# A change to a kernel

A Trainium2 kernel in raw Bass. Each change is traced through the code before it is run; then its result is given, and at the end why.

## The inputs

From the reference program:

~~~python
kernel_name = 'mk_xattn_seq_d2_seqx_r4_9bab84'
~~~

The reference program's inputs, by name, type and shape:

~~~text
x: float32 [8, 256, 256]
ctx_768: float32 [8, 77, 192]
mask_BxS2_if1: int32 [8, 77]
L0_xattn_ln1_g: float32 [4, 256]
L0_xattn_ln1_b: float32 [4, 256]
L0_xattn_w_qkv: float32 [4, 256, 3072]
L0_xattn_w_sa_o: float32 [4, 1024, 256]
L0_xattn_b_sa_o: float32 [4, 256]
L0_xattn_ln2_g: float32 [4, 256]
L0_xattn_ln2_b: float32 [4, 256]
L0_xattn_w_q: float32 [4, 256, 1024]
L0_xattn_w_kv: float32 [4, 192, 2048]
L0_xattn_w_ca_o: float32 [4, 1024, 256]
L0_xattn_b_ca_o: float32 [4, 256]
L0_xattn_ln3_g: float32 [4, 256]
L0_xattn_ln3_b: float32 [4, 256]
L0_xattn_w_ff1: float32 [4, 256, 1024]
L0_xattn_b_ff1: float32 [4, 1024]
L0_xattn_w_ff2: float32 [4, 1024, 256]
L0_xattn_b_ff2: float32 [4, 256]
L1_xattn_Wq: float32 [256, 2048]
L1_xattn_Wk: float32 [192, 2048]
L1_xattn_Wv: float32 [192, 2048]
L1_xattn_Wo: float32 [2048, 256]
L1_xattn_gamma: float32 [256]
L1_xattn_beta: float32 [256]
~~~

## The kernel

This version passes the check below. Parts that the changes do not touch are left out, as marked.

~~~python
from contextlib import ExitStack
import concourse.bass as bass
from concourse import mybir
F32 = mybir.dt.float32
F32R = mybir.dt.float32r
I32 = mybir.dt.int32
ALU = mybir.AluOpType
ACT = mybir.ActivationFunctionType
AX = mybir.AxisListType
P = 128
L = 4
B = 8
S = 256
C = 256
H = 16
D = 64
KC = 77
KP = 78
HF = 8
EPS = 1e-5
SCALE = D ** -0.5
SCALE_F = 256 ** -0.5
NPAIR = H // 2
CH = 1024
NA_LOW, NB, NC, NA_HIGH = 4, 8, 4, 4
PER_LAYER = NA_LOW + NB + NC + NA_HIGH
NSTREAM = NA_HIGH + L * PER_LAYER
NCHUNK = NSTREAM + 12
CW = B * KP
QK_USES = NPAIR * B
LAYER_USES = 2 * QK_USES + B
# ... lines 32 to 38 stand in the diff
K_REST = {(0, 1): 2, (0, 3): 3, (0, 7): 1, (1, 1): 4, (1, 3): 5, (1, 7): 6, (2, 1): 7}
K_LAST = 7
def b_bank_uses():
    n, of = 3, {"near": 1, ("k", 0): 2}
    for b in range(B):
        for p in range(NPAIR):
            if p % 2 == 0:
                of["v", b, p // 2] = n
                n += 1
            if (b, p) in K_REST:
                of["k", K_REST[b, p]] = n
                n += 1
            if p == 5:
                of["ln", b] = n
                n += 1
    return of, n - 1
B_USE_OF, B_VUSES = b_bank_uses()
LAYER_VUSES = A_VUSES * B + B_VUSES
O_AT = 0
QK_AT = [4 * CH, 6 * CH, 7 * CH, 3 * CH]
V_AT = [5 * CH, 5 * CH + 512, 2 * CH, 2 * CH + 512]
LOW_ORDER = [0, 2, 3, 1]
LOW_HI = ({0: (0, 1), 5: (6, 7)}, {})
LOW_HI_END = ({1: (2, 3), 3: (4, 5)}, {0: (2, 3), 2: (4, 5), 4: (6, 7)})
LOW_LO = ({2: (2,), 4: (4,)}, {1: (2,), 3: (4,), 5: (6,)})
LOW_LO_END = ({0: (0, 1), 2: (3,), 4: (5,), 5: (6, 7)}, {1: (3,), 3: (5,), 5: (7,)})
A_PIECES = {0: (0,), 1: (1,), 3: (2,), 4: (3,)}
A_PIECES_FIRST = {7: (1,)}
A_PIECES_FIRST_END = {6: (0,), 7: (2, 3)}
def build(nc, x, ctx_t, mask, wts, par, rows, rows_f, out):
    with ExitStack() as ctx:
        def sb(name, shape, dt=F32):
            return ctx.enter_context(nc.sbuf_tensor(name, shape, dt))
        def sem(name):
            return ctx.enter_context(nc.semaphore(name))
        w0h, w0l = sb("w0h", [P, 8 * CH], F32R), sb("w0l", [P, 8 * CH], F32R)
        w1h, w1l = sb("w1h", [P, 8 * CH], F32R), sb("w1l", [P, 8 * CH], F32R)
        staged = sb("staged", [P, CH])
        xres = sb("xres", [P, B + 1, 2, C])
        norm = sb("norm", [P, 2, C])
        htr = norm
        hTh, hTl = sb("hTh", [P, 2, S], F32R), sb("hTl", [P, 2, S], F32R)
        prob = sb("prob", [P, 2, 512])
        with nc.sbuf_tensor("landed", [P, 6 * CH], F32) as landed:
            pass
        qkh, qkl = sb("qkh", [P, 2, 512], F32R), sb("qkl", [P, 2, 512], F32R)
        vhl = sb("vhl", [P, 2, 2, 4, 128], F32R)
        pth, ptl = sb("pth", [P, 2, 512], F32R), sb("ptl", [P, 2, 512], F32R)
        part = sb("part", [P, S])
        otr = sb("otr", [P, 2, S])
        oth, otl = sb("oth", [P, 2, S], F32R), sb("otl", [P, 2, S], F32R)
        cTh, cTl = sb("cTh", [P, 2, CW], F32R), sb("cTl", [P, 2, CW], F32R)
        kbk = sb("kbk", [P, 2, 4 * KP], F32R)
        brow = sb("brow", [P, 3, C])
        pk = sb("pk", [P, 16])
        pn = sb("pn", [P, 4])
        ident = sb("ident", [P, P])
        stats = sb("stats", [P, 2, 6])
        mv = sb("mv", [P, 2, 2])
        vare = sb("vare", [P, 2])
        rstd = sb("rstd", [P, 2])
        half = sb("half", [P, 2])
        ones = sb("ones", [P, 1])
        eps = sb("eps", [P, 1])
        pace = sb("pace", [P, 1])
        warm = sb("warm", [P, 1])
        nmax = sb("nmax", [P, 2, 4])
        nbias = sb("nbias", [P, 2, 4])
        psums = sb("psums", [P, 2, 4])
        rsum = sb("rsum", [P, 2, 4])
        sc = [ctx.enter_context(nc.psum_tensor(f"sc{i}", [P, 512], F32)) for i in range(2)]
        pt = [ctx.enter_context(nc.psum_tensor(f"pt{i}", [P, 512], F32)) for i in range(2)]
        pv = [ctx.enter_context(nc.psum_tensor(f"pv{i}", [P, 512], F32)) for i in range(2)]
        pj = ctx.enter_context(nc.psum_tensor("pj", [P, 512], F32))
        po = ctx.enter_context(nc.psum_tensor("po", [P, 512], F32))
        def f(ap):
            return ap.bitcast(F32)
        x_in = sem("x_in")
        par_in = sem("par_in")
        pn_in = sem("pn_in")
# ... lines 119 to 153 left out
        a_pv = sem("a_pv")
        a_pc = sem("a_pc")
        a_ot = sem("a_ot")
# ... lines 157 to 264 left out
        def ln_rstd(pool, n):
            pool.wait_ge(ln_mv, n + 1)
            pool.tensor_tensor(vare[:, :], mv[:, :, 1], eps[:, :].to_broadcast([P, 2]), ALU.add).then_inc(ln_ve, 1)
# ... lines 268 to 276 left out
        def ln_turn(pe, use, n, bank=pj, full=pj_full, free=pj_free):
# ... lines 278 to 284 left out
        def ln_raw(dve, st, use, bank=pj, full=pj_full, hi=pj_hi, free=pj_free):
            dve.wait_ge(full, use)
            gb = pk[:, (st - 1) * 4:st * 4] if st else pn[:, :]
            for c in range(2):
                dve.tensor_scalar(htr[:, c, :], bank[:, c * S:(c + 1) * S], gb[:, c:c + 1],
                                  gb[:, 2 + c:3 + c], ALU.mult, ALU.add).then_inc((hi, free)[c], 1)
# ... lines 291 to 296 left out
        def ln_hi(act, use, free=pj_free):
# ... lines 298 to 333 left out
                last.then_inc(w_lo, 1)
        def high_half(i):
            at = 4 * CH + i * 512
            return staged[:, i % 2 * 512:i % 2 * 512 + 512], cols(W0, at, at + 512)
        def high_hi(act, l, i):
            src, (hi, lo) = high_half(i)
            if i % 2 == 0:
                act.wait_ge(stg_in, (l * PER_LAYER + PER_LAYER + i // 2 - 2) * 16)
            act.activation(hi, src, ACT.Copy).then_inc(w_hi, 1)
        def high_lo(pool, l, i):
            src, (hi, lo) = high_half(i)
            pool.wait_ge(w_hi, (l * PER_LAYER + PER_LAYER) * 2 + i + 1)
            last = pool.tensor_tensor(lo, src, f(hi), ALU.subtract)
            if i % 2:
                last.then_inc(w_lo, 1)
        def low_half(i):
            at = LOW_ORDER[i // 2] * CH + i % 2 * 512
            return staged[:, i % 2 * 512:i % 2 * 512 + 512], cols(W0, at, at + 512)
        def low_hi(act, l, i):
            src, (hi, lo) = low_half(i)
            if i % 2 == 0:
                act.wait_ge(stg_in, (l * PER_LAYER + NA_HIGH + i // 2 - 2) * 16)
            act.activation(hi, src, ACT.Copy).then_inc(w_hi, 1)
        def low_lo(pool, l, i):
            src, (hi, lo) = low_half(i)
            pool.wait_ge(w_hi, (l * PER_LAYER + NA_HIGH) * 2 + i + 1)
            last = pool.tensor_tensor(lo, src, f(hi), ALU.subtract)
            if i % 2:
                last.then_inc(w_lo, 1)
        def a_qk_pe(pe, i, use, ln):
            pe.wait_ge(pj_free, use - 1 + GIVEN)
            pe.wait_ge(ln_hT, ln + GIVEN)
            at = QK_AT[i // 2] + (i % 2) * 512
            for qk in range(2):
                for c in range(2):
                    w = at + qk * 256 + c * P
                    last = mm3(pe, pj[:, qk * S:(qk + 1) * S], cols(W0, w, w + P),
                               (hTh[:, c, :], hTl[:, c, :]), c == 0, c == 1)
            last.then_inc(pj_full, 1)
        def a_qk_act(act, i, use):
            act.wait_ge(pj_full, use)
            act.activation(qkh[:, i % 2, 0:S], pj[:, 0:S], ACT.Copy, scale=SCALE)
            act.activation(qkh[:, i % 2, S:2 * S], pj[:, S:2 * S], ACT.Copy).then_inc(pj_hi, 1)
        def a_qk_dve(dve, i, use):
            dve.wait_ge(pj_hi, use)
            dve.scalar_tensor_tensor(qkl[:, i % 2, 0:S], pj[:, 0:S], SCALE, f(qkh[:, i % 2, 0:S]),
                                     ALU.mult, ALU.subtract)
            dve.tensor_tensor(qkl[:, i % 2, S:2 * S], pj[:, S:2 * S], f(qkh[:, i % 2, S:2 * S]), ALU.subtract)\
                .then_inc(pj_free, 1)
        def a_v_pe(pe, v, use, ln):
            i, tile = v
            pe.wait_ge(v_free, use - 1 + GIVEN)
            pe.wait_ge(ln_hT, ln + GIVEN)
            for kt in ((0, 1) if tile is None else (tile,)):
                for c in range(2):
                    w = V_AT[i] + c * 256
                    last = mm3(pe, vb[:, kt * 256:(kt + 1) * 256],
                               (hTh[:, c, kt * P:(kt + 1) * P], hTl[:, c, kt * P:(kt + 1) * P]),
                               cols(W0, w, w + 256), c == 0, c == 1)
            last.then_inc(v_full, 1)
        def v_parts(v):
            i, tile = v
            if tile is None:
                return (vhl[:, i % 2, :, :, 0:D], vhl[:, i % 2, :, :, D:2 * D],
                        vb[:, :].rearrange("p (k h d) -> p k h d", k=2, h=4))
            return (vhl[:, i % 2, tile, :, 0:D], vhl[:, i % 2, tile, :, D:2 * D],
                    vb[:, tile * 256:(tile + 1) * 256].rearrange("p (h d) -> p h d", h=4))
        def a_v_act(act, v, use):
            hi, lo, src = v_parts(v)
            act.wait_ge(v_full, use)
            act.activation(hi, src, ACT.Copy).then_inc(v_hi, 1)
        def a_v_dve(dve, v, use):
            hi, lo, src = v_parts(v)
            dve.wait_ge(v_hi, use)
            dve.tensor_tensor(lo, src, f(hi), ALU.subtract).then_inc(v_free, 1)
        def a_slot_pe(pe, a, s, mode, b0=None, c1=None):
            new, old = mode != "tail", (lambda k: s - k >= 0 or mode != "first")
            at = lambda k: old(k) and (new or s - k < 0)
            N = lambda k, j: a.heads + (s - k) * 2 + j + 1
            def out_of(k, j):
# ... lines 414 to 424 stand in the diff
                    v = vhl[:, (p // 2) % 2, kt, (p % 2) * 2 + j, :]
                    pe.matmul(o, v, pth[:, j, kt * S:(kt + 1) * S], start=kt == 0, stop=False)
                    last = pe.matmul(o, v, ptl[:, j, kt * S:(kt + 1) * S], start=False, stop=kt == 1)
                last.then_inc(a_pv, 1)
            def turn(j, k=1):
                pe.wait_ge(a_nm, N(k, j))
                if old(k + 1):
                    pe.wait_ge(a_pl, N(k + 1, j))
                for kt in range(2):
                    for q in range(2):
# ... lines 435 to 441 stand in the diff
                if old(1):
                    pe.wait_ge(a_ex, N(1, 1))
                elif a.l:
                    pe.wait_ge(c_gl, a.past)
                for q in range(2):
                    qs, ks = slice(q * P, (q + 1) * P), slice(S, 2 * S)
                    for n, (w, m) in enumerate(((qkh, qkh), (qkl, qkh), (qkh, qkl))):
                        for j in range(2):
                            r = slice(D * j, D * j + D)
                            last = pe.matmul(sc[j][:, q * S:(q + 1) * S], w[r, s % 2, qs], m[r, s % 2, ks],
                                             start=n == 0, stop=n == 2)
                            if q == 1 and n == 2:
                                last.then_inc(a_sc, 1)
            if c1:
                c_slot_pe(pe, c1, 2, "tail")
            if new and s == A_LN:
                ln_turn(pe, a.vuses + A_LN_USE, a.lns + 1, vb, v_full, v_free)
            if mode == "last" and s == 7:
                b_qk_pe(pe, 0, a.uses + NPAIR, a.lns + 2, 1)
            elif new:
                a_qk_pe(pe, (s + 1) % NPAIR, a.uses + s + 1, a.lns + (2 if s == 7 else 1))
            if b0:
                b_scores_pe(pe, b0, 0, "first")
# ... lines 465 to 471 stand in the diff
                if p == 4 and mode == "first":
                    pe.wait_ge(w_lo, a.l * PER_LAYER + NA_HIGH + 4)
                if p == 0 and mode != "first":
                    pe.wait_ge(a_xr, a.t)
                elif p == 0 and a.l:
                    pe.wait_ge(b_xr, a.l * B)
                for q in range(2):
                    qs = slice(q * P, (q + 1) * P)
                    w = O_AT + p * 256
                    last = mm3(pe, po[:, q * C:(q + 1) * C], (oth[:, p % 2, qs], otl[:, p % 2, qs]),
                               cols(W0, w, w + 256), p == 0 and q == 0, p == NPAIR - 1, lint=True)
                last.then_inc(a_op, 1)
            if new and s in A_V and not (s == 7 and mode == "last"):
                a_v_pe(pe, A_V[s], a.vuses + A_VNTH[s], a.lns + (2 if s == 7 else 1))
            if mode == "last" and s == 6:
                pe.wait_ge(w_lo, a.l * PER_LAYER + NA_HIGH + NA_LOW + NB)
                if a.l == 0:
                    pe.wait_ge(setup_g, 5)
                k_part_pe(pe, 0, a.vuses + A_VNTH[7], 0, KN)
            if mode == "last" and s == 7:
# ... lines 492 to 500 stand in the diff
            at = lambda k: old(k) and (new or s - k < 0)
            N = lambda k, j: a.heads + (s - k) * 2 + j + 1
            def hi(j):
                act.wait_ge(a_tp, N(1, j))
                if old(2):
                    act.wait_ge(a_pv, N(2, j))
                elif a.l:
# ... lines 508 to 514 stand in the diff
                act.wait_ge(a_mx, N(0, j))
                if old(1):
                    act.wait_ge(a_tp, N(1, j))
                elif a.l:
                    act.wait_ge(c_gw, a.past)
                for q in range(2):
                    last = act.activation(prob[:, j, q * S:(q + 1) * S], sc[j][:, q * S:(q + 1) * S], ACT.Exp,
                                          bias=nmax[:, j, q:q + 1], accum_out=psums[:, j, q:q + 1])
                last.then_inc(a_ex, 1)
            if at(1):
                hi(0)
            if new:
                exp(0)
            if b0:
                b_exp_act(act, b0, 0, "first")
            if mode == "first" and s == 2:
                act.wait_ge(par_in, a.l * 32 + 32)
                act.wait_ge(pn_in, a.l * 16 + 16)
            if new and s == A_LN:
# ... lines 534 to 540 stand in the diff
            if mode == "last" and s == 7:
                act.wait_ge(a_sc, a.heads + 2 * s)
                b_qk_act(act, 0, a.uses + NPAIR, 1)
            elif new:
                if old(1):
                    act.wait_ge(a_sc, a.heads + 2 * s)
                a_qk_act(act, (s + 1) % NPAIR, a.uses + s + 1)
            if b0:
                act.wait_ge(a_sc, a.heads)
                b_qk_act(act, 1, b0.uses + 1, 2)
            if new and s == 6:
                ln_hi(act, a.vuses + A_LN_USE, v_free)
            if new:
                exp(1)
            if new and s in A_V and not (s == 7 and mode == "last"):
                if old(2):
                    act.wait_ge(a_pv, N(2, 1))
                a_v_act(act, A_V[s], a.vuses + A_VNTH[s])
            if mode == "last" and s >= 6:
                act.wait_ge(a_pv, N(2, 1))
            if mode == "last" and s == 6:
                k_part_act(act, 0, a.vuses + A_VNTH[7], 0, KN)
            if mode == "last" and s == 7:
                k_part_act(act, 0, a.vuses + A_VNTH[7] + 1)
            if b0:
# ... lines 566 to 571 stand in the diff
                    low_hi(act, a.l, i)
        def a_slot_dve(dve, a, s, mode, b, b0=None):
            new, old = mode != "tail", (lambda k: s - k >= 0 or mode != "first")
            at = lambda k: old(k) and (new or s - k < 0)
            N = lambda k, j: a.heads + (s - k) * 2 + j + 1
            def top(j):
                dve.wait_ge(a_sc, N(0, j))
                dve.tensor_reduce(nmax[:, j, 0:2], sc[j][:, :].rearrange("p (q k) -> p q k", q=2), AX.X, ALU.max,
                                  negate=True).then_inc(a_mx, 1)
            def inverse(j):
                dve.wait_ge(a_ex, N(0, j))
                dve.reciprocal(rsum[:, j, 0:2], psums[:, j, 0:2]).then_inc(a_rc, 1)
            def lo(j):
                dve.wait_ge(a_ph, N(1, j))
                dve.tensor_tensor(ptl[:, j, :], pt[j][:, :], f(pth[:, j, :]), ALU.subtract).then_inc(a_pl, 1)
            def add(k, j):
                p = (s - k) % NPAIR
                dve.wait_ge(a_pc, N(k, j))
                if j == 0 and old(k + 2):
                    dve.wait_ge(a_ol, a.pairs + (s - k) - 1)
                elif j == 0 and a.l:
                    dve.wait_ge(b_ol, a.past)
                r = slice(D * j, D * j + D)
                dve.tensor_tensor(otr[r, p % 2, :], pv[0][r, j * S:(j + 1) * S], part[r, :], ALU.add)\
# ... lines 596 to 601 stand in the diff
                b_top_dve(dve, b0, 0)
            if at(1):
                lo(0)
            if b0:
                b_inverse_dve(dve, b0, 0)
            if new:
                top(1)
            if s == 0 and mode == "first" and a.l:
                residual(dve, c_f2, a.past, c_xr, B - 1, a.l * 24, pv[0])
            if new:
                inverse(0)
            if s == 2 and mode != "first":
                residual(dve, a_op, a.pairs, a_xr, b - 1, a.biases)
            if mode == "first" and s == 1 and a.l == 0:
                dve.wait_ge(x_next, 16)
            if mode == "first" and s == 7 and a.l == 0:
                dve.wait_ge(x_rest, 16)
            if new and s == 1:
                ln_stats(dve, following(b, mode), a.lns + 1)
            if new and s == 3:
# ... lines 622 to 628 stand in the diff
                a_qk_dve(dve, (s + 1) % NPAIR, a.uses + s + 1)
            if b0:
                b_qk_dve(dve, 1, b0.uses + 1, 2)
            if new:
                inverse(1)
            if new and s in A_V and not (s == 7 and mode == "last"):
                a_v_dve(dve, A_V[s], a.vuses + A_VNTH[s])
            if mode == "last" and s == 6:
# ... lines 637 to 644 stand in the diff
            dve.tensor_tensor(xs(b), bank[:, :].rearrange("p (q c) -> p q c", q=2), xs(b), ALU.add)\
                .then_inc(done, 1)
        def add_bias(pool, b, st):
            bias = brow[:, st:st + 1, :].to_broadcast([P, 2, C])
            pool.tensor_tensor(xs(b), xs(b), bias, ALU.add).then_inc(xb, 1)
        def pair_hi(pool, out_sem, count_out, hi_sem, m):
            pool.wait_ge(out_sem, count_out)
            pool.tensor_tensor(oth[:, m, :], otr[:, m, :], ones[:, :].to_broadcast([P, S]), ALU.mult)\
                .then_inc(hi_sem, 1)
        def pair_lo(pool, hi_sem, lo_sem, count, m):
            pool.wait_ge(hi_sem, count)
            pool.tensor_tensor(otl[:, m, :], otr[:, m, :], f(oth[:, m, :]), ALU.subtract)\
                .then_inc(lo_sem, 1)
        def a_slot_pool(pool, a, s, mode, b, l):
            new, old = mode != "tail", (lambda k: s - k >= 0 or mode != "first")
            at = lambda k: old(k) and (new or s - k < 0)
            N = lambda k, j: a.heads + (s - k) * 2 + j + 1
            def over_sum(j):
                v = prob[:, j, :].rearrange("p (q k) -> p q k", q=2)
                pool.wait_ge(a_rc, N(0, j))
                pool.tensor_tensor(v, v, rsum[:, j, 0:2].unsqueeze(2).to_broadcast([P, 2, S]),
                                   ALU.mult).then_inc(a_nm, 1)
            if new:
                over_sum(0)
                if mode == "first":
                    for i in LOW_LO[l > 0].get(s, ()):
                        low_lo(pool, l, i)
                for i in (A_PIECES_FIRST if mode == "first" else A_PIECES).get(s, ()):
                    split_piece(pool, W1, b * CH, l * PER_LAYER + b + NA_HIGH + NA_LOW, i)
                if s == 2:
                    ln_rstd(pool, a.lns + 1)
                if s == 5:
                    if mode == "first":
                        pool.wait_ge(par_in, a.l * 32 + 32)
                    pool.wait_ge(ln_nm, a.lns + 1)
                    add_bias(pool, b, 0)
                if s == 6:
                    ln_lo(pool, a.lns + 1)
                over_sum(1)
            if at(1):
                g = a.pairs + (s - 1)
                if old(3):
                    pool.wait_ge(a_op, g - 1)
                elif l:
                    pool.wait_ge(b_op, l * QK_USES)
                pair_hi(pool, a_ot, N(1, 1), a_oh, (s - 1) % 2)
                pair_lo(pool, a_oh, a_ol, g + 1, (s - 1) % 2)
            if mode == "first":
                for i in LOW_LO_END[l > 0].get(s, ()):
                    low_lo(pool, l, i)
                for i in A_PIECES_FIRST_END.get(s, ()):
                    split_piece(pool, W1, b * CH, l * PER_LAYER + b + NA_HIGH + NA_LOW, i)
        BQ, BK, BV, BO = 0, 2 * CH, 4 * CH, 6 * CH
        KN = K_NEAR * KP
        def k_store(p):
            reg, at = ((w0h, 4 * CH + p * 2 * CW) if p < 3 else (w0l, 4 * CH + (p - 3) * 2 * CW) if p < 6
                       else ((w1h, w1l)[p - 6], BK))
            return reg[:, at:at + 2 * CW].rearrange("p (t n) -> p t n", t=2)
        cbh = qkh[:, :, S:S + KP]
        cbl = qkl[:, :, S:S + KP]
        def k_product(pe, o, p, a, b):
            w = BK + p * 256
            mm3(pe, o, cols(W1, w, w + P), (cTh[:, 0, a:b], cTl[:, 0, a:b]), True, False)
            return mm2_rest(pe, o, cols(W1, w + P, w + 2 * P), (cTh[:, 1, a:b], None), True, "moving")
        def b_qk_pe(pe, i, use, ln, near=None):
            pe.wait_ge(pj_free, use - 1 + GIVEN)
            pe.wait_ge(ln_hT, ln + GIVEN)
            if near is not None:
                k_product(pe, pj[:, S:S + KN], near, 0, KN)
            for c in range(2):
                w = BQ + i * 256 + c * P
                last = mm3(pe, pj[:, 0:S], cols(W1, w, w + P), (hTh[:, c, :], hTl[:, c, :]), c == 0, c == 1)
            last.then_inc(pj_full, 1)
        def b_qk_act(act, i, use, near=None):
            act.wait_ge(pj_full, use)
            if near is not None:
                act.activation(k_store(near)[:, 0, 0:KN], pj[:, S:S + KN], ACT.Copy)
            act.activation(qkh[:, i % 2, 0:S], pj[:, 0:S], ACT.Copy, scale=SCALE).then_inc(pj_hi, 1)
        def b_qk_dve(dve, i, use, near=None):
            dve.wait_ge(pj_hi, use)
# ... lines 725 to 730 left out
        def k_part_pe(pe, i, use, a=KN, b=CW):
            pe.wait_ge(v_free, use - 1 + GIVEN)
            k_product(pe, vb[:, 0:b - a], i, a, b).then_inc(v_full, 1)
        def k_part_act(act, i, use, a=KN, b=CW):
            act.wait_ge(v_full, use)
            act.activation(k_store(i)[:, 0, a:b], vb[:, 0:b - a], ACT.Copy).then_inc(v_hi, 1)
        def k_part_dve(dve, i, use, a=KN, b=CW):
# ... lines 738 to 742 left out
        def k_fetch(sp, l, b, p):
# ... lines 744 to 747 left out
            elif b == 0:
# ... lines 749 to 774 left out
        def b_turn_pe(pe, a, p, mode):
            new, old = mode != "tail", (lambda k: p - k >= 0 or mode != "first")
# ... lines 777 to 805 left out
        def b_out_pe(pe, a, p, mode):
            new, old = mode != "tail", (lambda k: p - k >= 0 or mode != "first")
            N = lambda k: a.pairs + (p - k) + 1
            if old(3) and (new or p - 3 < 0):
# ... lines 810 to 815 left out
                else:
                    pe.wait_ge(a_ot, a.own * 2)
# ... lines 818 to 823 left out
        def b_proj_pe(pe, a, p, mode):
            new, old = mode != "tail", (lambda k: p - k >= 0 or mode != "first")
            N = lambda k: a.pairs + (p - k) + 1
            if old(5) and (new or p - 5 < 0):
# ... lines 828 to 831 left out
                elif pp == 0:
# ... lines 833 to 870 left out
        def b_slot_act(act, a, p, mode):
            new, old = mode != "tail", (lambda k: p - k >= 0 or mode != "first")
            N = lambda k: a.pairs + (p - k) + 1
            if old(2) and (new or p - 2 < 0):
# ... lines 875 to 878 left out
                else:
                    act.wait_ge(a_pv, a.own * 2)
# ... lines 881 to 897 left out
            if new and p % 2 == 0:
                if old(3):
                    act.wait_ge(b_pv, N(3))
                else:
                    act.wait_ge(a_pv, a.own * 2)
# ... lines 903 to 915 left out
        def b_slot_dve(dve, a, p, mode, b):
            new, old = mode != "tail", (lambda k: p - k >= 0 or mode != "first")
# ... lines 918 to 939 left out
            if old(3) and (new or p - 3 < 0):
# ... lines 941 to 946 left out
                for j in range(2):
                    r = slice(D * j, D * j + D)
                    dve.tensor_tensor(otr[r, n, :], pv[0][r, j * S:(j + 1) * S], part[r, :], ALU.add)\
# ... lines 950 to 963 left out
        def b_slot_pool(pool, a, p, mode, b, l):
            new, old = mode != "tail", (lambda k: p - k >= 0 or mode != "first")
# ... lines 966 to 990 left out
        def c_slot_pe(pe, a, m, mode, b0=None):
            new, old = mode != "tail", (lambda k: m - k >= 0 or mode != "first")
            N = lambda k: a.pairs + (m - k) + 1
            def project():
# ... lines 995 to 998 left out
                elif mm_ == 0:
# ... lines 1000 to 1009 left out
            if b0:
                b_turn_pe(pe, b0, m, "tail")
            if new:
# ... lines 1013 to 1015 left out
                elif m < 2:
# ... lines 1017 to 1024 left out
            if b0:
                b_out_pe(pe, b0, m, "tail")
            if projects and m > 0:
                project()
            if b0:
                b_proj_pe(pe, b0, m, "tail")
            if new and m == 4:
                ln_turn(pe, a.uses + 1, a.lns + 1)
        def c_slot_act(act, a, m, mode):
            new = mode != "tail"
# ... lines 1035 to 1065 left out
        def c_slot_dve(dve, a, m, mode, b):
            if m == 3 and mode != "first":
                residual(dve, c_f2, a.pairs, c_xr, b - 1, a.biases, pv[0])
            if mode != "tail":
# ... lines 1070 to 1093 left out
        def batches(eng, stage, l, slot, begin=0):
            def at(b):
                return At(eng, l, b, stage)
            a = at(0)
            for i in range(begin, 8):
                slot(a, i, "first", 0)
            with eng.Fori(1, B - 1) as b:
                a = at(b)
                for i in range(8):
                    slot(a, i, "steady", b)
            a = at(B - 1)
# ... lines 1105 to 1153 left out
        def chunk_dst(i):
            j = (i - 4) // 2
            at = i * CH if i < 4 else (j * CH if i % 2 == 0 else 4096 + j * CH)
            return cols(W0, at, at + CH)
# ... lines 1158 to 1162 left out
        def halves(eng, before, slot):
            for hb in range(2):
# ... lines 1165 to 1171 left out
                for k in range(4):
                    slot(4 * hb + 4, 4, k, "tail")
        def final_pe(pe):
            def turn(t):
                pe.wait_ge(f_xc, t + 1)
                for c in range(2):
                    for q in range(2):
                        last = pe.transpose(pj[:, c * S + q * P:c * S + (q + 1) * P],
                                            norm[:, q, c * P:(c + 1) * P], ident[:, :])
                last.then_inc(f_tt, 1)
            turn(0)
# ... lines 1183 to 1210 left out
            def slot(t, b4, k, mode):
                new, old = mode != "tail", (lambda j: k - j >= 0 or mode != "first")
# ... lines 1213 to 1259 left out
                if new and k == 2:
                    pe.wait_ge(f_tl, t + 1)
                    turn(t + 1)
            halves(pe, before, slot)
        def final_act(act):
# ... lines 1265 to 1282 left out
            def slot(t, b4, k, mode):
                new, old = mode != "tail", (lambda j: k - j >= 0 or mode != "first")
# ... lines 1285 to 1308 left out
        def final_dve(dve):
# ... lines 1310 to 1334 left out
            def slot(t, b4, k, mode):
                new, old = mode != "tail", (lambda j: k - j >= 0 or mode != "first")
# ... lines 1337 to 1349 left out
                if new:
# ... lines 1351 to 1356 left out
                    dve.tensor_tensor(v, sc[m][:, 0:KOH].rearrange("p (h k) -> p h k", h=4)[:, :, 0:KC],
                                      bias, ALU.add).then_inc(f_mb, 1)
# ... lines 1359 to 1363 left out
                if k == 2 and mode != "first":
                    dve.wait_ge(f_op, t * 4)
                    dve.tensor_tensor(xs(t - 1), po[:, :].rearrange("p (q c) -> p q c", q=2), xs(t - 1), ALU.add)\
# ... lines 1367 to 1394 left out
                if k == 3 and mode != "first":
                    dve.wait_ge(ln_rs, t + 24 * L + 1)
                    dve.wait_ge(f_xn, t)
                    for q in range(2):
                        last = dve.scalar_tensor_tensor(yout[:, q, :], yout[:, q, :], rstd[:, q:q + 1],
                                                        GB[:, 1, :], ALU.mult, ALU.add)
                    last.then_inc(f_y, 1)
            halves(dve, before, slot)
        def final_pool(pool):
            def slot(t, b4, k, mode):
                new, old = mode != "tail", (lambda j: k - j >= 0 or mode != "first")
# ... lines 1406 to 1448 left out
        def _(pe):
# ... lines 1450 to 1455 left out
            for l in range(L):
# ... lines 1457 to 1465 left out
                a_slot_pe(pe, a, 0, "tail", b0)
                b_slot_pe(pe, b0, 1, "first", 0)
                a_slot_pe(pe, a, 1, "tail")
# ... lines 1469 to 1474 left out
                a = At(pe, l, B, 2)
                c_slot_pe(pe, a, 0, "tail")
                if l + 1 < L:
                    pe.wait_ge(w_lo, (l + 1) * PER_LAYER + NA_HIGH)
                    a_qk_pe(pe, 0, a.uses + 1, a.lns + 1)
                c_slot_pe(pe, a, 1, "tail")
                if l + 1 < L:
                    a_v_pe(pe, A_V[7], a.vuses, a.lns + 1)
                else:
                    c_slot_pe(pe, a, 2, "tail")
            barrier(pe, 1)
            final_pe(pe)
        @block.scalar
        def _(act):
            def params(l):
                act.dma_start(pk[:, :], par[l, :, 4:20])\
                    .then_inc(par_in, 16)
                act.dma_start(brow[:, :, :], rows[l, :, :].rearrange("r c -> (r c)")
                              .partition_broadcast(P).rearrange("p (r c) -> p r c", r=3))\
                    .then_inc(par_in, 16)
            act.dma_start(pn[:, :], par[0, :, 0:4]).then_inc(pn_in, 16)
            act.wait_ge(setup_v, 3)
            act.activation(warm[:, :], eps[:, :], ACT.Exp)
            ln_hi(act, 1, v_free)
            for k in (1, 2, 3):
                act.wait_ge(first_in[k - 1], 16)
                if k == 1:
                    act.wait_ge(w_hi, 2)
                act.activation(first_dst(k)[0], landing[(None, 6, 7, 0)[k]], ACT.Copy).then_inc(w_hi, 2)
            a_qk_act(act, 0, 1)
            a_v_act(act, A_V[7], 2)
            act.wait_ge(setup_g, 4)
            act.activation(cTh[64:P, 1, :], f(cTl[64:P, 1, :]), ACT.Copy).then_inc(setup_g, 1)
            for l in range(L):
                if l:
                    act.wait_ge(xb, 24 * l)
                    act.wait_ge(c_gl, l * QK_USES)
                params(l)
                batches(act, 0, l, lambda a, s, mode, b: a_slot_act(act, a, s, mode))
                act.dma_start(pn[:, :], par[l + 1, :, 0:4]).then_inc(pn_in, 16)
                a, b0 = At(act, l, B, 0), At(act, l, 0, 1)
                a_slot_act(act, a, 0, "tail", b0)
                b_batches(act, 1, l, lambda a, p, mode, b: b_slot_act(act, a, p, mode), 1)
                a, c0 = At(act, l, B, 1), At(act, l, 0, 2)
                for m in range(3):
                    b_slot_act(act, a, m, "tail")
                    c_slot_act(act, c0, m, "first")
                b_batches(act, 2, l, lambda a, m, mode, b: c_slot_act(act, a, m, mode), 3)
                act.activation(warm[:, :], eps[:, :], ACT.Exp)
                if l + 1 < L:
                    a = At(act, l, B, 2)
                    a_qk_act(act, 0, a.uses + 1)
                    a_v_act(act, A_V[7], a.vuses)
            barrier(act, 1)
            final_act(act)
        @block.vector
        def _(dve):
            dve.sem_inc(pj_free, GIVEN)
            dve.sem_inc(v_free, GIVEN)
            dve.sem_inc(ln_hT, GIVEN)
            dve.memset(half[:, :], -0.5).then_inc(setup_v, 1)
            dve.memset(ones[:, :], 1.0).then_inc(setup_v, 1)
            dve.memset(eps[:, :], EPS).then_inc(setup_v, 1)
            dve.memset(f(kbk[:, :, :]), 0.0).then_inc(setup_v, 1)
            dve.wait_ge(x_in, 16)
            dve.wait_ge(setup_v, 4)
            ln_stats(dve, 0, 0)
            dve.wait_ge(stg_in, 16)
            hi, lo = first_dst(0)
            dve.tensor_copy(hi, staged[:, :]).then_inc(w_hi, 2)
            ln_apply(dve, 0, 0)
            dve.wait_ge(w_hi, 2)
            dve.tensor_tensor(lo, staged[:, :], f(hi), ALU.subtract).then_inc(w_lo, 1)
            dve.wait_ge(pn_in, 16)
            ln_raw(dve, 0, 1, vb, v_full, v_hi, v_free)
            ln_lo(dve, 0)
            dve.wait_ge(w_hi, 4)
            dve.tensor_tensor(first_dst(1)[1], landing[6], f(first_dst(1)[0]), ALU.subtract).then_inc(w_lo, 1)
            a_qk_dve(dve, 0, 1)
            for l in range(L):
# ... lines 1555 to 1560 stand in the diff
                b_batches(dve, 1, l, lambda a, p, mode, b: b_slot_dve(dve, a, p, mode, b), 3)
                a, c0 = At(dve, l, B, 1), At(dve, l, 0, 2)
                for m in range(3):
                    b_slot_dve(dve, a, m, "tail", B)
                    for i in ((), (0,), (1, 2))[m]:
                        c_copy_dve(dve, c0, i, "first")
                    c_norm_dve(dve, c0, m, "first", 0)
                for m in (3, 4):
                    c_slot_dve(dve, c0, m, "first", 0)
                b_slot_dve(dve, a, 5, "tail", B)
                b_batches(dve, 2, l, lambda a, m, mode, b: c_slot_dve(dve, a, m, mode, b), 5)
                a = At(dve, l, B, 2)
                if l + 1 < L:
                    a_qk_dve(dve, 0, a.uses + 1)
                else:
                    c_slot_dve(dve, a, 3, "tail", B)
            barrier(dve, 1)
            final_dve(dve)
        @block.gpsimd
        def _(pool):
            pool.memset(ident[:, :], 0.0).then_inc(setup_g, 1)
            pool.wait_ge(setup_g, 1)
            pool.affine_select(out=ident[:, :], in_=ident[:, :], compare_op=ALU.not_equal, fill=1.0, base=0,
                               pattern=[[-1, P]], channel_multiplier=1).then_inc(setup_g, 1)
            ln_rstd(pool, 0)
            pool.wait_ge(ctx_in, 32)
            for e, raw in enumerate((ctx_raw0, ctx_raw1)):
                last = pool.tensor_scalar(cTh[:, e, :], raw, 1.0, 1.0, ALU.mult, ALU.mult)
            last.then_inc(setup_g, 1)
            pool.wait_ge(setup_g, 3)
            for e, raw in enumerate((ctx_raw0, ctx_raw1)):
                last = pool.tensor_tensor(cTl[:, e, :], raw, f(cTh[:, e, :]), ALU.subtract)
            last.then_inc(setup_g, 1)
            pool.wait_ge(w_lo, 2)
            for k in (2, 3):
                pool.wait_ge(w_hi, 2 * k + 2)
                hi, lo = first_dst(k)
                pool.tensor_tensor(lo, landing[(None, 6, 7, 0)[k]], f(hi), ALU.subtract).then_inc(w_lo, 1)
            for l in range(L):
                batches(pool, 0, l, lambda a, s, mode, b: a_slot_pool(pool, a, s, mode, b, l))
                a, b0 = At(pool, l, B, 0), At(pool, l, 0, 1)
                a_slot_pool(pool, a, 0, "tail", B, l)
                b_batches(pool, 1, l, lambda a, p, mode, b: b_slot_pool(pool, a, p, mode, b, l), 0)
                a, c0 = At(pool, l, B, 1), At(pool, l, 0, 2)
                for m in range(4):
                    b_slot_pool(pool, a, m, "tail", B, l)
                    for i in ((), (0,), (1, 2), (3,))[m]:
                        c_rest_pool(pool, c0, i)
                    if m == 2:
                        ln_rstd(pool, c0.lns + 1)
                b_batches(pool, 2, l, lambda a, m, mode, b: c_slot_pool(pool, a, m, mode, b), 4)
            barrier(pool, 1)
            final_pool(pool)
def _chunks(v):
    import numpy as np
    def tiles(w, n):
        if w.shape[0] == 192:
            w = np.concatenate([w, w[128:]])
        r = w.shape[0] // 128
        return w.reshape(r, 128, -1, n).transpose(1, 0, 2, 3)
    def a_chunks(l):
        w = v["L0_xattn_w_qkv"][l]
        q, k, vv = w[:, 0:1024], w[:, 1024:2048], w[:, 2048:3072]
        qk = np.stack([tiles(q, 128), tiles(k, 128)], axis=0).transpose(1, 3, 0, 2, 4)
        vg = tiles(vv, 256).transpose(0, 2, 1, 3)
        o = tiles(v["L0_xattn_w_sa_o"][l], 256)
        o = o.reshape(128, 2, 1024)
        qk = qk.reshape(128, 4, 1024)
        vg = vg.reshape(128, 2, 1024)
        low = [o[:, 0], vg[:, 1], qk[:, 3], o[:, 1]]
        high = [qk[:, 0], vg[:, 0], qk[:, 1], qk[:, 2]]
        return low, high
    def b_chunks(l):
        w = v["L0_xattn_w_kv"][l]
        q = tiles(v["L0_xattn_w_q"][l], 128).transpose(0, 2, 1, 3).reshape(128, 2, 1024)
        k = tiles(w[:, 0:1024], 128).transpose(0, 2, 1, 3).reshape(128, 2, 1024)
        vv = tiles(w[:, 1024:2048], 256).transpose(0, 2, 1, 3).reshape(128, 2, 1024)
        o = tiles(v["L0_xattn_w_ca_o"][l], 256).reshape(128, 2, 1024)
        return [t[:, i] for t in (q, k, vv, o) for i in range(2)]
    def c_chunks(l):
# ... lines 1641 to 1686 left out
~~~

## The check

Each version is built for the chip and then run in the instruction-level simulator with its race detector on. The run must end, and the outputs must be finite and agree with the reference within bounds. A version can fail by a data race, a semaphore race, a deadlock, NaN or inf, wrong values, a read of memory that it has not written, or a refusal by the build. The simulator fills memory that was never written with NaN and refuses most reads of bytes that still belong to an earlier tile. The race detector takes semaphore waits and drains, with what follows from them, as order. Queue order serves between TensorE's matmuls and transposes, except in the row-tile case below; on another engine it does not order a compute instruction's write after an earlier compute instruction's read, whatever the distance. It also counts as data races, when nothing orders them, two engines on one PSUM bank and 32-partition quadrant, reads included; two matmuls from different row tiles of one tiling mode into one bank and quadrant; and two Pool instructions in which different Q7 cores both read or both write the same 16 partitions, the cores being counted from each operand's start partition. A wait on an engine's compute instruction covers its earlier compute instructions. Most reads of SBUF or PSUM bytes last written under another tensor's name are refused, padding included.

## Change 1, to the kernel above

~~~diff
--- before.py
+++ after.py
@@ -32,7 +32,6 @@
 A_V = {0: (0, 1), 1: (1, 0), 2: (1, 1), 3: (2, None), 5: (3, None), 7: (0, 0)}
 A_VNTH = {0: 1, 1: 2, 2: 3, 3: 4, 5: 6, 7: 7}
 A_LN, A_LN_USE = 4, 5
-A_TURN_EARLY = (4, 6)
 A_V_DONE = [1, 3, 4, 6]
 A_VUSES = 7
 K_NEAR = 3
@@ -414,11 +413,9 @@
                 p = (s - k) % NPAIR
                 pe.wait_ge(a_pl, N(k, j))
                 pe.wait_ge(v_free, a.vuses + A_V_DONE[p // 2] - (A_VUSES if s < k else 0) + GIVEN)
-                if j == 1:
-                    pe.wait_ge(a_ot, N(k, 0))
-                elif old(k + 1):
+                if j == 0 and old(k + 1):
                     pe.wait_ge(a_ot, N(k + 1, 1))
-                elif a.l:
+                elif j == 0 and a.l:
                     pe.wait_ge(c_xr, a.l * B)
                 o = pv[0][:, j * S:(j + 1) * S]
                 for kt in range(2):
@@ -435,7 +432,7 @@
                         last = pe.transpose(pt[j][:, kt * S + q * P:kt * S + (q + 1) * P],
                                             prob[:, j, q * S + kt * P:q * S + (kt + 1) * P], ident[:, :])
                 last.then_inc(a_tp, 1)
-            if at(1) and s - 1 not in A_TURN_EARLY:
+            if at(1):
                 turn(0)
             if new:
                 pe.wait_ge(pj_free, a.uses + s + GIVEN)
@@ -465,7 +462,6 @@
                 b_qk_pe(pe, 1, b0.uses + 1, b0.lns + 1, 2)
             if at(1):
                 turn(1)
-                out_of(1, 0)
             if at(2):
                 p = (s - 2) % NPAIR
                 pe.wait_ge(a_ol, a.pairs + (s - 2) + 1)
@@ -492,9 +488,8 @@
                 k_part_pe(pe, 0, a.vuses + A_VNTH[7] + 1)
             if b0:
                 b_v_pe(pe, 0, b0.vuses + B_USE_OF["v", 0, 0], 0)
-            if new and s in A_TURN_EARLY:
-                turn(0, 0)
             if at(1):
+                out_of(1, 0)
                 out_of(1, 1)
         def a_slot_act(act, a, s, mode, b0=None):
             new, old = mode != "tail", (lambda k: s - k >= 0 or mode != "first")
@@ -508,7 +503,7 @@
                     act.wait_ge(c_f2, a.past)
                 act.activation(pth[:, j, :], pt[j][:, :], ACT.Copy).then_inc(a_ph, 1)
             def halves_meet(k, j):
-                act.wait_ge(a_pv, N(k, j))
+                act.wait_ge(a_pv, N(k, 1))
                 src, dst = (slice(D, P), slice(0, D)) if j == 0 else (slice(0, D), slice(D, P))
                 act.activation(part[dst, :], pv[0][src, j * S:(j + 1) * S], ACT.Copy).then_inc(a_pc, 1)
             def exp(j):
@@ -534,7 +529,6 @@
                 ln_raw_act(act, 1 if mode == "last" else 0, a.vuses + A_LN_USE)
             if at(1):
                 hi(1)
-                halves_meet(1, 0)
             if mode == "first":
                 for i in LOW_HI[a.l > 0].get(s, ()):
                     low_hi(act, a.l, i)
@@ -566,6 +560,7 @@
                 act.wait_ge(a_pv, a.heads - 4)
                 b_v_act(act, 0, b0.vuses + B_USE_OF["v", 0, 0])
             if at(1):
+                halves_meet(1, 0)
                 halves_meet(1, 1)
             if mode == "first":
                 for i in LOW_HI_END[a.l > 0].get(s, ()):
@@ -596,6 +591,9 @@
                     .then_inc(a_ot, 1)
             if new and s == 0 and mode == "first":
                 a_v_dve(dve, A_V[7], a.vuses)
+            if at(2):
+                add(2, 0)
+                add(2, 1)
             if new:
                 top(0)
             if b0:
@@ -622,7 +620,6 @@
                 ln_apply(dve, following(b, mode), a.lns + 1)
             if at(1):
                 lo(1)
-                add(1, 0)
             if mode == "last" and s == 7:
                 b_qk_dve(dve, 0, a.uses + NPAIR, 1)
             elif new:
@@ -637,8 +634,6 @@
                 k_part_dve(dve, 0, a.vuses + A_VNTH[7], 0, KN)
             if mode == "last" and s == 7:
                 k_part_dve(dve, 0, a.vuses + A_VNTH[7] + 1)
-            if at(1):
-                add(1, 1)
         def residual(dve, full, count, done, b, xbs, bank=po):
             dve.wait_ge(full, count)
             dve.wait_ge(xb, xbs)
@@ -1555,6 +1550,7 @@
                 batches(dve, 0, l, lambda a, s, mode, b: a_slot_dve(dve, a, s, mode, b))
                 a, b0 = At(dve, l, B, 0), At(dve, l, 0, 1)
                 a_slot_dve(dve, a, 0, "tail", B, b0)
+                a_slot_dve(dve, a, 1, "tail", B)
                 for p in (1, 2):
                     b_slot_dve(dve, b0, p, "first", 0)
                 a_slot_dve(dve, a, 2, "tail", B)
~~~

### Trace

1. The diff, hunk by hunk:
   - `A_TURN_EARLY` is deleted.
   - `out_of`: the wait `a_ot >= N(k, 0)` for j=1 goes. j=0 keeps `a_ot >= N(k+1, 1)`, or `c_xr` for a layer's first pair. It writes bank `pv[0]`.
   - PE `turn(0)` now runs at every `at(1)` slot (banks `pt`, semaphore `a_tp`).
   - PE `out_of(1, 0)` moves from just after `turn(1)` to the slot end, before `out_of(1, 1)`. The early `turn(0, 0)` goes.
   - Act `halves_meet` waits for `a_pv >= N(k, 1)` for both halves (`pv[0]`, `part`, `a_pc`).
   - Act `halves_meet(1, 0)` moves to the slot end, next to `halves_meet(1, 1)`.
   - DVE `add(1, 0)` and `add(1, 1)` go. `add(2, 0)` and `add(2, 1)` appear at the head of the next slot (`pv[0]`, `part`, `otr`, `a_ot`).
   - DVE gains `a_slot_dve(dve, a, 1, "tail", B)`.

2. Deleted name. The two printed uses, `s - 1 not in A_TURN_EARLY` and `s in A_TURN_EARLY`, both go. No other printed line names it. `turn(j, k=1)` keeps its default, and every remaining call is at k=1.

3. Transpose order. Do semaphore counts still rise in order? Slot s issues `turn(0)` then `turn(1)`, giving `a_tp` = heads+2(s-1)+1 and then +2. For slots 5 and 7, pair 4's and pair 6's first half was formerly turned at the end of the preceding slot; it now falls at the same place as in other slots. The printed waits `a_tp >= N(1, j)` in `hi` and `exp` match. This closes on counts.

4. Trips for pairs. In mode "first", slot 1 on PE issues `out_of(1, 0)` and `out_of(1, 1)` for pair 0, raising `a_pv` to 1 and 2. Act slot 1 waits for 2 and raises `a_pc` to 1 and 2. DVE slot 2 has `at(2)` true and runs both adds with N(2, 0)=1 and N(2, 1)=2, raising `a_ot` to 2. Slot 2's `out_of(1, 0)` has `old(2)` true and waits for `a_ot >= N(2, 1)` = 2. In steady slot 0, s-k = -2 is pair 6 of the previous batch, and `p = (s - k) % NPAIR` = 6. The tail gives pair 6 at s=0 and pair 7 at s=1. At s=2, `s - k < 0` is false, so no add is repeated. The counts agree.

5. Can the added tail call or the later adds make a cycle? Pool at the end of slot s waits for `a_ot >= N(1, 1)`, which now comes from DVE slot s+1's head. That add needs `a_ol >= a.pairs + (s - 1) - 1` in pair counts, published by Pool in an earlier slot, and `a_pc` from Act's end of slot s. Act needs PE's end of slot s, which passed `a_ol` for pair s-2, published by Pool at the end of slot s-1. DVE's work in slot s precedes the add and does not wait on Pool's end of slot s. In the tail, DVE slot 0 finishes the `b0` work, then slot 1 adds pair 7, needing PE's tail-0 end, which itself needs pair 6's add at DVE tail 0. No cycle shows in the printed lines.

6. Is `part` overwritten too soon? Act's write for pair s-1 follows `a_pv >= N(1, 1)`. PE passed `a_ot >= N(2, 1)` first, so both adds of pair s-2 have read `part`. The same chain guards the next matmul into `pv[0]`. `otr` has two slots, and `old(k + 2)` with k=2 waits for pair s-4's `a_ol`, the previous user of that parity. All three are closed.

7. Does dropping `pe.wait_ge(a_ot, N(k, 0))` let PE write `pv[0]` for j=1 while another engine reads j=0? Act's new wait `act.wait_ge(a_pv, N(k, 1))` holds both reads until the second group has finished, and DVE follows Act through `a_pc`. PE against the readers is closed. The two groups are sequential and use disjoint column halves, so one group's start flag does not disturb an open group.

8. What orders Act against DVE on the same bank? The old chain was: `add(1, 0)` raises `a_ot` to N(1, 0); `out_of(1, 1)` waits for that; `halves_meet(1, 1)` waits for `out_of(1, 1)`. Thus DVE's j=0 read preceded Act's j=1 read. The removed wait carried this order too.

9. The same place now, pair 0 with `a.heads`=0. Act issues, in succession, j=0: reads `pv[0][64:128, 0:256]`, writes `part[0:64]`, `a_pc`=1; then j=1: reads `pv[0][0:64, 256:512]`, `a_pc`=2. Both waits are already satisfied by `a_pv`=2. DVE slot 2 runs `add(2, 0)` after `dve.wait_ge(a_pc, N(k, j))` with N(2, 0)=1. It reads `pv[0][0:64, 0:256]`. Act's j=1 and DVE's j=0 reads share one 2 KiB bank and quadrants 0 and 1. The Trainium skill's PSUM page says that two engines on one bank and quadrant collide, reads included, even at disjoint columns.

10. Does some other wait cover Act's j=1 read? `a_pc`=1 marks only the j=0 copy; a wait covers earlier instructions, not the next one. For pair 0 the `a_ol` branch is not taken and `a.l` is 0, so no further wait stands there. DVE's slot-1 waits on Act, `a_ex`, `pj_hi` and `v_hi`, all name Act instructions issued before the slot-end `halves_meet`. For later pairs, `a_ol` concerns pair s-4, older still. `add(2, 1)` waits for 2, but it comes after. The suspicion stays open.

11. The other half: `add(2, 1)` reads quadrants 2 and 3 after `a_pc`=2, so both Act copies are complete. That pairing is safe.

12. Weighing. Shapes, engines and counts are legal, and no wait cycle was found. The unordered pair is `add(2, 0)` on DVE against `halves_meet(1, 1)` on Act, on `pv[0]` quadrants 0 and 1. It first occurs at layer 0, batch 0, pair 0 and recurs for every self-attention pair. The check counts this as a data race, so the expected failure is a PSUM bank conflict.

Verdict before the run: it fails with a data race (chance of passing: 6 in 100).

### Result

The version failed with a data race.

~~~text
PsumBankConflict: PSUM bank conflict (core 0): DVE READ(pv0) and the earlier Activation READ(pv0) both use PSUM bank 4, partitions 0-31, and nothing orders them: the earlier instruction is Activation instruction #32 and engine DVE is only synchronized with Activation instructions through #31.
Prior Instruction I-24308 : ACT Activation wait:S[a_pv]>=2 out=[dt.float32@part_set+16384:[[256, 64], [1, 256]]] in=[dt.float32@pv0_set+256:[[512, 64], [1, 256]], 0, 1, 0] func=ActivationFunctionType.Copy  update:S[a_pc]++1
Current Instruction I-33005 : DVE TensorTensor wait:S[a_pc]>=1 out=[dt.float32@otr_set:[[512, 64], [1, 256]]] in=[dt.float32@pv0_set:[[512, 64], [1, 256]], dt.float32@part_set:[[256, 64], [1, 256]]] op=AluOpType.add  update:S[a_ot]++1
~~~

## Trying a fix

Step 9 found this fault: the message's `a_pc`>=1 on DVE is `add(2, 0)`, and Activation #32 (`a_pv`>=2) is `halves_meet(1, 1)`, synchronized only through #31. The first add must wait for the second copy's count, `N(k, 1)`, keeping both adds in place.

~~~diff
--- before.py
+++ after.py
@@ -582,5 +582,5 @@
             def add(k, j):
                 p = (s - k) % NPAIR
-                dve.wait_ge(a_pc, N(k, j))
+                dve.wait_ge(a_pc, N(k, 1))
                 if j == 0 and old(k + 2):
                     dve.wait_ge(a_ol, a.pairs + (s - k) - 1)
~~~

With `a_pc` at `N(k, 1)`, both Activation reads of `pv[0]` are complete before either add starts; the next pair's copies stay behind `a_ot` through PE. The new wait adds no cycle, because `add(2, 1)` already needed that count and follows at once, and no remaining wait asks for `a_ot` at `N(k, 0)`, the first add's count. Counts and space are unchanged. What remains is a second race or deadlock hidden behind this one, perhaps at the stage boundary with its left-out lines, which looks unlikely. Chance of passing: 88 in 100.

The patched version passed the check.

The run confirms that the pair is ordered and that the feared race or deadlock at the stage boundary does not show; the patched version was not run on a chip. The patch cures the fault. It gives up the overlap of `add(2, 0)` with the second copy, an overlap that the shared bank and quadrants forbid. For j=1 the awaited count is unchanged.

## Why change 1 failed

The rule that decides the case stands in the check's text and on the Trainium skill's PSUM page: two engines on one bank and quadrant conflict, reads included. Before the change, PE's `pe.wait_ge(a_ot, N(k, 0))` put the j=0 add before the second product, and Act's j=1 copy waited for that product.

On a chip: the PSUM page measures ScalarE read against VectorE read raising `PSUM_COLLISION`, with wrong data, when the reads overlap in time. Whether they overlap here was not run.

The trace in hindsight. The forecast was right, for the right cause. Steps 8 to 10 decided it.

Recounted: `a_pc` 1 and 2, `a_pv` 2 and quadrants 0 and 1 hold for pair 0; the message reports the first of these quadrants. Step 10's list of DVE's slot-1 waits on Act leaves out `a_ph`, for which `lo` waits; Act's `hi` raises it before the slot-end copies, so the finding stands.

The patched version's pass supports step 5's finding of no cycle and the closures of steps 6 and 7. Steps 5 and 10 took in left-out lines only so far as printed ones show them.

To carry over. When a semaphore wait is removed or work is moved past one, check that every two accesses by different engines to one PSUM bank and quadrant, reads included, are still ordered one way or the other. A wait for the data that a reader uses does not by itself cover the other engine's next access there.
